# A change to a kernel

A Trainium2 kernel in raw Bass. Each change is traced through the code before it is run; then its result is given, and at the end why.

## The inputs

From the reference program:

~~~python
kernel_name = 'mk_metaformer_d4_conv_nhwc128_r4_5825f9'
~~~

The reference program's inputs, by name, type and shape:

~~~text
x: float32 [32, 16, 16, 32]
L0_conv_w_qkv: float32 [32, 384]
L0_conv_w_out: float32 [128, 32]
L0_conv_b_out: float32 [32]
L0_conv_ln_scale: float32 [32]
L0_ffn_sigma: float32 [16]
L0_ffn_phi: float32 [1024, 16]
L0_ffn_M_u: float32 [4, 3, 32, 32]
L0_ffn_M_phi_plus: float32 [4, 16, 32, 32]
L0_ffn_M_phi_minus: float32 [4, 16, 32, 32]
L0_ffn_log_weights: float32 [4]
L0_ffn_gumbel: float32 [4]
L1_conv_Wa1: float32 [32, 16]
L1_conv_ba1: float32 [16]
L1_conv_Wa2: float32 [32, 16]
L1_conv_ba2: float32 [16]
L1_conv_Wb1: float32 [32, 16]
L1_conv_bb1: float32 [16]
L1_conv_Wb2: float32 [32, 16]
L1_conv_bb2: float32 [16]
L1_conv_ln2_g: float32 [16]
L1_conv_ln2_b: float32 [16]
L1_conv_Wg: float32 [32, 32]
L1_conv_bg: float32 [32]
L1_conv_Wz: float32 [16, 32]
L1_conv_bz: float32 [32]
L1_ffn_W: float32 [32, 32]
L1_ffn_V: float32 [32, 32]
L1_ffn_gamma: float32 [32]
L1_ffn_beta: float32 [32]
L2_conv_W: float32 [9, 32, 32]
L2_ffn_gate_w: float32 [16, 32]
L2_ffn_gate_b: float32 [16]
L2_ffn_weight1: float32 [16, 33, 128]
L2_ffn_weight2: float32 [16, 129, 32]
L3_conv_W: float32 [9, 32, 32]
L3_ffn_W: float32 [32, 32]
L3_ffn_V: float32 [32, 32]
L3_ffn_gamma: float32 [32]
L3_ffn_beta: float32 [32]
~~~

## The kernel

This version passes the check below. Parts that the changes do not touch are left out, as marked.

~~~python
from contextlib import ExitStack
import concourse.bass as bass
from concourse import mybir
F32 = mybir.dt.float32
I32 = mybir.dt.int32
ALU = mybir.AluOpType
ACT = mybir.ActivationFunctionType
AX = mybir.AxisListType.X
P = 128
B, H, W, C = 32, 16, 16, 32
T = H * W
NQ = P // C
G = B // NQ
NT = T // NQ
CH = 4
BANK = G * T // CH
QH = NT // CH
TC = T // CH
HEADS, DH = 4, 32
KF = 16
FRACS = 4
AR = 3
CT = 16
E, HID, TOPK = 16, 128, 8
TAPS = 9
LN_CONV, LN_TOK = 1e-6, 1e-5
BUSY = {2: 2, 3: 2, 4: 1, 5: 1, 7: 0}
BUSY_ROW, BUSY_START, BUSY_BACK = 1, 3, 1
BUSY_EXPERTS = (4, 1, 2, 1, 4)
WX_EARLY = [0, 2]
FILT_FROM = 5
ACT_BD = 3
RES = 8
PASS = T // RES
HALF = G // 2
STEPS = 18
STRIP_Q, NQ_STRIPS, R_NORMS = 2, 2, [2, 5, 7]
BUSY_BN = (3, 1, 2)
SETTLED = 2.0 ** -20
CONSTS = [("centre", P), ("mean32", P), ("ident", P), ("quarter", P), ("ones", 1), ("par16", 8)]
W_ATTN = [("wv_t", P), ("wo_bd", P), ("wk", NQ * P), ("wq", NQ * P), ("bout", 1), ("lnsc", 1)]
W_STU = [("phi_cols", T), ("sigma", 1), ("lw", FRACS), ("gum", FRACS)]
W_LATE = [("wa", P), ("wb", P), ("wg", P), ("ab_bias", 4 * CT), ("bg", 1), ("wz", 8 * C), ("wz_rows", P), ("g2", 1),
          ("b2", 1), ("bz", 1),
          ("rwt0", P), ("rvt0", P), ("rgam0", 1), ("rbet0", 1), ("band0", 3 * P),
          ("rwt1", P), ("rvt1", P), ("rgam1", 1), ("rbet1", 1), ("band1", 3 * P),
          ("gwc", NQ * E), ("gb", 1), ("w2b", E)]
def width(parts):
    return sum(n for _, n in parts)
def build(nc, force_steps=False, **d):
    x, out = d["x"], d["out"]
    with ExitStack() as ctx:
        def sb(name, shape, dt=F32):
            return ctx.enter_context(nc.sbuf_tensor(name, shape, dt))
        def sem(name):
            return ctx.enter_context(nc.semaphore(name))
        xQ = sb("xQ", [P, G, T])
        xR = sb("xR", [P, NT, B])
        xN = xR[:, :, :].rearrange("p (g k) c -> p g k c", g=G)
        xn = sb("xn", [P, G * T])
        xnQ = xn[:, :].rearrange("p (g t) -> p g t", g=G)
        xnH = xR[:, :, :].rearrange("p t b -> p (t b)").rearrange("p (h g w) -> p h g w", h=H, g=G)
        sq = sb("sq", [P, 2, BANK])
        lnv = sb("lnv", [P, 2, BANK])
        rs = sb("rs", [P, 2, BANK])
        attn_scratch = sb("attn_scratch", [P, 9216])
        N_FILT, N_RAW, N_TOEP = (AR + T) * C, FRACS * C * C, (T + T // 2 + T // 4 + T // 8) * C
        arena = sb("arena", [P, N_FILT + N_RAW + N_TOEP])
        bank = ctx.enter_context(nc.psum_tensor("bank", [P, 8, BANK], F32))
        def pack(name, parts):
            tile = sb("sb_" + name, [P, width(parts)])
            at, cols = 0, {}
            for part, n in parts:
                cols[part] = tile[:, at:at + n]
                at += n
            return tile, cols
        consts, c_ = pack("consts", CONSTS)
        centre = c_["centre"]
        mean32 = c_["mean32"]
        ident, ones, quarter = c_["ident"], c_["ones"], c_["quarter"]
        par16 = c_["par16"]
        w_attn, c_ = pack("w_attn", W_ATTN)
        wq = c_["wq"].rearrange("p (q n) -> p q n", q=NQ)
        wk = c_["wk"].rearrange("p (q n) -> p q n", q=NQ)
        wv_t, wo_bd, bout, lnsc = c_["wv_t"], c_["wo_bd"], c_["bout"], c_["lnsc"]
        wvo = sb("wvo", [P, NQ, P])
# ... lines 87 to 94 left out
        SEG_T = [T, T // 2, T // 4, T // 8]
        SEG_AT = [0, T, T + T // 2, T + T // 2 + T // 4]
        toep = arena[:, N_FILT + N_RAW:].rearrange("p (t e) -> p t e", e=C)
        N_DIFF = (2 * QH - 1) * 4 * C
        diff12, diff32 = (arena[:, n * N_DIFF:(n + 1) * N_DIFF].rearrange("p (t e) -> p t e", e=C) for n in range(2))
        x01 = arena[:, 2 * N_DIFF:2 * N_DIFF + QH * B]
        both = arena[:, 2 * N_DIFF + QH * B:2 * N_DIFF + 2 * QH * B]
# ... lines 102 to 116 left out
        def S(name):
            if name not in s:
                s[name] = sem(name)
            return s[name]
        def chunkQ(a, j):
            return a[:, 2 * j:2 * j + 2, :]
        def tokens(a, j):
            return a[:, :, TC * j:TC * j + TC]
        def by_batch(a):
            return a.rearrange("p (g t) -> p g t", g=G)
        def flat(a, j):
            return a[:, j * BANK:(j + 1) * BANK]
        xQf = xQ[:, :, :].rearrange("p g t -> p (g t)")
        xRf = xR[:, :, :].rearrange("p t b -> p (t b)")
        LN_TRI, LN_RNN = 3, 4
        def grid_cols(a, k):
            return a.rearrange("p (n j) -> p n j", j=W)[:, :, 4 * k:4 * k + 4]
        LN_EPS = [LN_CONV, LN_TOK, LN_TOK, LN_CONV, LN_TOK, LN_CONV, LN_TOK, LN_CONV, LN_TOK]
        def var_bank(i):
            return (4 if i // CH == LN_TRI else 6) + i % 2
        def ln_centre(pe, i, src):
            pe.matmul(bank[:, i % CH, :], centre, src, start=True, stop=True).then_inc(S("ln_centred"), 1)
        def ln_spread(pe, i):
            pe.wait_ge(S("ln_squared"), i + 1)
            if i >= 2:
                pe.wait_ge(S("ln_logged"), i - 1)
            pe.matmul(bank[:, var_bank(i), :], mean32, sq[:, i % 2, :], start=True, stop=True)\
                .then_inc(S("ln_var"), 1)
        def ln_pe(pe, k, src, ready, centre_of=ln_centre):
            ready(0)
            centre_of(pe, CH * k, src(0))
            for j in range(CH):
                if j + 1 < CH:
                    ready(j + 1)
                    centre_of(pe, CH * k + j + 1, src(j + 1))
                ln_spread(pe, CH * k + j)
        def ln_centre_r(pe, i, src):
            q = i % CH
            for r in range(NQ):
                last = pe.matmul(bank[C * r:C * r + C, q, :], centre[:, C * q:C * q + C], src[:, :, r:T:NQ],
                                 start=True, stop=True)
            last.then_inc(S("ln_centred"), 1)
        def ln_pe_r(pe, k, src, ready):
            def ready_at(q):
                if q == 0:
                    ready()
                if q >= STRIP_Q:
                    pe.wait_ge(S("strips"), NQ_STRIPS * R_NORMS.index(k) + q - STRIP_Q + 1)
            def centre_of(pe, i, s):
                if i % CH >= STRIP_Q:
                    ln_centre(pe, i, strips[:, i % CH - STRIP_Q, :])
                else:
                    ln_centre_r(pe, i, s)
            ln_pe(pe, k, lambda q: src, ready_at, centre_of)
        strips = attn_scratch[:, 0:NQ_STRIPS * BANK].rearrange("p (k n) -> p k n", n=BANK)
        def copy_strips(dve, src):
            for q in range(STRIP_Q, NQ):
                for r in range(NQ):
                    last = dve.tensor_copy(by_batch(strips[C * r:C * r + C, q - STRIP_Q, :]),
                                           src[C * q:C * q + C, :, r:T:NQ])
                last.then_inc(S("strips"), 1)
        def ln_apply_r(dve, q, i):
            dve.tensor_tensor(xn[:, :].rearrange("p (n g q) -> p q g n", g=G, q=NQ)[:, q], by_batch(bank[:, q, :]),
                              by_batch(rs[:, i % 2, :]), ALU.mult).then_inc(S("ln_applied"), 1)
        def ln_square(act, i):
            act.wait_ge(S("ln_centred"), i + 1)
            if i >= 2:
                act.wait_ge(S("ln_var"), i - 1)
            act.activation(sq[:, i % 2, :], bank[:, i % CH, :], ACT.Square).then_inc(S("ln_squared"), 1)
        def ln_rstd(act, i):
            act.wait_ge(S("ln_var"), i + 1)
            if i >= 2:
                act.wait_ge(S("ln_rstd"), i - 1)
            act.activation(lnv[:, i % 2, :], bank[:, var_bank(i), :], ACT.Ln, bias=LN_EPS[i // CH])\
                .then_inc(S("ln_logged"), 1)
            act.wait_ge(S("ln_logged"), i + 1)
            if i >= 2:
                act.wait_ge(S("ln_applied"), i - 1)
            act.activation(rs[:, i % 2, :], lnv[:, i % 2, :], ACT.Exp, scale=-0.5).then_inc(S("ln_rstd"), 1)
        def ln_act(act, k):
            ln_square(act, CH * k)
            for j in range(CH):
                if j + 1 < CH:
                    ln_square(act, CH * k + j + 1)
                ln_rstd(act, CH * k + j)
        def ln_dve(dve, k, apply=None):
            for j in range(CH):
                i = CH * k + j
                dve.wait_ge(S("ln_rstd"), i + 1)
                if apply is None:
                    dve.tensor_tensor(flat(xn, j), bank[:, j, :], rs[:, i % 2, :], ALU.mult)\
                        .then_inc(S("ln_applied"), 1)
                else:
                    apply(j, i)
        at = [0, attn_scratch]
        def cut(n):
            at[0] += n
            assert at[0] <= (9216 if at[1] is attn_scratch else 24000)
            return at[1][:, at[0] - n:at[0]]
        def buf(n, k=2):
            return cut(n * k).rearrange("p (k n) -> p k n", k=k)
# ... lines 218 to 233 left out
        U = CH * NQ
        XM_END = 12288
# ... lines 236 to 239 left out
        assert at[0] == XM_END
        xmQ = by_batch(xm)
        a_in = cut(1024)
        b_in = cut(1024)
# ... lines 244 to 261 left out
        at[0] = XM_END
        carry = cut(H * 6 * B).rearrange("p (h w b) -> p h w b", h=H, w=6)
        at[0] = 0
        lg = cut(1024).rearrange("p (j t) -> p j t", j=4)
# ... lines 266 to 278 left out
        def filter_turn(i, part):
            n = 2 * (i - FILT_FROM) + part
            return [n] if 0 <= n < C // 2 else []
        def back(j, q, r):
            return xQ[C * q:C * q + C, :, TC * j + r:TC * j + TC:NQ]
        def before(h, r):
            return y_[:, h, RES - 1, 0:PASS, :] if r == 0 else y_[:, h, r - 1, 1:PASS + 1, :]
        xsQ = by_batch(xRf)
        def state_sum(i, r):
            at_r = [a[:, :, r:T:RES].rearrange("p (h g) n -> p h g n", h=2) for a in ([xsQ, xnQ][i], xQ)]
            return at_r[0], at_r[1], y_[:, :, r, 1:PASS + 1, :].rearrange("p h n g -> p h g n")
        def store(engine, qs):
            for half in range(2):
                engine.wait_ge(S("out_rows"), half + 1)
                gs = slice(G // 2 * half, G // 2 * half + G // 2)
                for q in qs:
                    engine.dma_start(out.rearrange("(g q) h w c -> q (h w) g c", q=NQ)[q]
                                     .rearrange("(r k) g c -> r g k c", k=8)[:, gs],
                                     xN[C * q:C * q + C, gs, :, :]).then_inc(S("stored"), 16)
# ... lines 298 to 303 left out
            def load(name, dst, src):
                sp.dma_start(dst, src).then_inc(S(name), 16)
# ... lines 306 to 325 left out
        def _(pool):
            n = [0]
            def link(ins):
                n[0] += 1
                ins.then_inc(S("pool_step"), 1)
                pool.wait_ge(S("pool_step"), n[0])
# ... lines 332 to 335 left out
            def q_normalise(u):
                pool.wait_ge(S("q_weight"), u + 1)
                if u >= 3:
                    pool.wait_ge(S("attn_ps"), u - 2)
                link(pool.tensor_tensor(qn[:, u % 3, :], qe[:, u % 2, :], qw[:, u % 2, :], ALU.mult))
                pool.sem_inc(S("q_norm"), 1)
# ... lines 342 to 358 left out
            def add_states(i):
                pool.wait_ge(S("x_early"), RES * (i + 1))
                pool.wait_ge(S("verdict"), i + 1)
                by_steps = pool.value_load(unsettled[0:1, i:i + 1], min_val=0, max_val=1)
                with pool.If(by_steps != 0):
                    pool.wait_ge(S("y_final"), i + 1)
                    for r in range(RES):
                        pool.tensor_tensor(*state_sum(i, r), ALU.add).then_inc(S(f"x_again{i}"), 1)
                        pool.wait_ge(S(f"x_again{i}"), r + 1)
                pool.sem_inc(S(f"x_rnn{i}"), 1)
            pool.wait_ge(S("x_tri"), CH)
            link(pool.memset(carry[:, :, 0, :], 0.0))
            link(pool.memset(carry[:, :, 5, :], 0.0))
            pool.sem_inc(S("edges"), 1)
            add_states(0)
            add_states(1)
        @block.tensor
        def _(pe):
            mm = pe.matmul
            def full(ps, lhsT, rhs):
                return mm(ps, lhsT, rhs, start=True, stop=True)
            def keep_busy(n, k, cols=BANK):
                for _ in range(n):
                    full(bank[:, k, 0:cols], ident, consts[:, 0:cols])
            pe.wait_ge(S("wvo_zero"), 1)
            for _ in range(BUSY_START):
                full(bank[:, 4, :], wvo[:, 0, :], wvo[:, :, :])
            pe.wait_ge(S("consts_in"), 16)
            ln_pe(pe, 0, ln_src[0], lambda j: pe.wait_ge(S("xq_in"), j + 1))
            def filters(m):
                if m == 0:
                    pe.wait_ge(S("phi_cols"), 1)
                    pe.wait_ge(S("wm_seg"), 1)
                else:
                    pe.wait_ge(S("filt_sb"), m)
                for e in (2 * m, 2 * m + 1):
                    last = full(bank[:, 1, (e % 2) * T:(e % 2 + 1) * T],
                                wm_raw.rearrange("p f (d e) -> p (f d) e", e=C)[:, :, e], phi_cols)
                last.then_inc(S("filt_ps"), 1)
            pe.wait_ge(S("w_attn_in"), 16)
            pe.wait_ge(S("ln_logged"), CH)
            full(bank[:, 6, 0:P], wv_t, wo_bd).then_inc(S("wvo_ps"), 1)
            def attn_proj(u):
                j, q = divmod(u, NQ)
                pe.wait_ge(S("ln_applied"), j + 1)
                if u == 0:
                    pe.wait_ge(S("ln_applied"), CH)
                    pe.wait_ge(S("wvo"), 1)
                if u >= 2:
                    pe.wait_ge(S("k_exp"), u - 1)
                full(bank[:, 5 * (u % 2), :], wk[:, q, :], flat(xn, j)).then_inc(S("k_ps"), 1)
                if u >= 1:
                    pe.wait_ge(S("q_shift"), u)
                full(bank[:, 2, :], wq[:, q, :], flat(xn, j)).then_inc(S("q_ps"), 1)
                if u >= 1:
                    pe.wait_ge(S("v_sb"), u)
                for i in range(4):
                    last = full(bank[:, 4, i * P:(i + 1) * P], xn[:, j * BANK + i * P:j * BANK + (i + 1) * P],
                                wvo[:, q, :])
                last.then_inc(S("v_ps"), 1)
            def attn_mid(u):
                pe.wait_ge(S("k_exp"), u + 1)
                if u >= 1:
                    pe.wait_ge(S("k_rows"), u)
                for i in range(4):
                    last = pe.transpose(bank[:, 3, i * P:(i + 1) * P], kE[:, u % 2, i * P:(i + 1) * P], ident)
                last.then_inc(S("k_tr"), 1)
            def attn_ctx(u):
                pe.wait_ge(S("k_rows"), u + 1)
                pe.wait_ge(S("v_sb"), u + 1)
                if u >= 1:
                    pe.wait_ge(S("ctx_sb"), u)
                for g in range(2):
                    for h in range(2):
                        i = 2 * g + h
                        last = mm(bank[:, 6, g * P:(g + 1) * P], kN[:, u % 2, i * P:(i + 1) * P],
                                  vo[:, u % 2, i * P:(i + 1) * P], start=(h == 0), stop=(h == 1))
                last.then_inc(S("ctx_ps"), 1)
            def attn_out(u):
                j, q = divmod(u, NQ)
                pe.wait_ge(S("ctx_sb"), u + 1)
                pe.wait_ge(S("q_norm"), u + 1)
                if j >= 1:
                    pe.wait_ge(S("attn_y"), j)
                for g in range(2):
                    last = full(bank[C * q:C * q + C, 7, g * T:(g + 1) * T], cwt[:, u % 3, g, :],
                                qn[:, u % 3, g * T:(g + 1) * T])
                last.then_inc(S("attn_ps"), 1)
# ... lines 447 to 459 left out
            def attention_done(j):
                pe.wait_ge(S("filt_sb"), C // 2)
                pe.wait_ge(S("attn_y"), [1, 2, CH, CH][j])
            ln_pe(pe, 1, ln_src[1], attention_done)
            keep_busy(BUSY[2], 4)
            ln_pe_r(pe, 2, xQ, lambda: pe.wait_ge(S("x_attn"), CH))
            pe.wait_ge(S("ln_applied"), 3 * CH)
            def lag(seg, m):
                return toep[:, SEG_AT[seg] + 4 * m:SEG_AT[seg] + 4 * m + 4, :]
            def onto(k, lo, hi, lhs, cols, at, start=False, stop=False, **kw):
                return mm(bank[:, k, lo * B:hi * B], lhs, cols[:, at * B:(at + hi - lo) * B], start=start, stop=stop, **kw)
            for seg, lo, hi in ((3, 0, 8), (2, 8, 16), (1, 16, 32)):
                pe.wait_ge(S(f"toep{seg}_in"), 16 * NQ)
                for m in range(hi):
                    t0 = max(lo, m)
                    last = onto(4 + lo // 16, t0 % 16, t0 % 16 + hi - t0, lag(seg, m), xn, t0 - m,
                                start=(m == 0 and seg != 2), stop=(m == hi - 1), skip_group_check=(seg >= 2))
                if hi % 16 == 0:
                    last.then_inc(S("stu_ps"), 1)
            pe.wait_ge(S("toep0_in"), 16 * NQ)
            pe.wait_ge(S("stu_halves"), 3)
            for n, m in enumerate([QH] + [m for m in range(1, 2 * QH) if m != QH]):
                lo, hi = max(0, m - QH), min(QH, m)
                last = onto(3, lo, hi, lag(0, m + QH), x01, lo + QH - m, start=(n == 0), stop=(n == 2 * QH - 2))
            last.then_inc(S("both_ps"), 1)
            for k, first, diff in ((6, 2 * QH, diff12), (7, 3 * QH, diff32)):
                for m in range(first - QH):
                    lo = max(0, m + 2 * QH - first)
                    onto(k, lo, QH, lag(0, m), xn, first + lo - m, start=(m == 0))
                    for j, bk, m_centre, m_spread in ((0, 6, 4, 8), (1, 7, 2, 6), (2, 7, 14, 18)):
                        if k == bk and m == m_centre:
                            pe.wait_ge(S("x_stu"), j + 1)
                            ln_centre(pe, CH * LN_TRI + j, tokens(xQ, j))
                        if k == bk and m == m_spread:
                            ln_spread(pe, CH * LN_TRI + j)
                for m in range(1, 2 * QH):
                    lo, hi = max(0, m - QH), min(QH, m)
                    onto(k, lo, hi, diff[:, 4 * (m - 1):4 * m, :], xn, (QH if k == 6 else 0) + lo + QH - m)
                pe.wait_ge(S("both_sb"), 1)
                mm(bank[:, k, :], ident, both, start=False, stop=True).then_inc(S("stu_ps"), 1)
            keep_busy(BUSY[3], 6)
            pe.wait_ge(S("x_stu"), CH)
            ln_centre(pe, CH * LN_TRI + CH - 1, tokens(xQ, CH - 1))
            ln_spread(pe, CH * LN_TRI + CH - 1)
            pe.wait_ge(S("w_late_in"), 16)
            pe.wait_ge(S("ln_applied"), 4 * CH)
            for k in range(2):
                for m in range(16):
                    cols = (xnH[:, m, :, :].rearrange("p g w -> p (g w)") if k == 0
                            else xmQ.rearrange("p g (h w) -> p (g h) w", w=W)[:, :, m])
                    last = full(bank[:, 4 * k + m // 4, (m % 4) * P:(m % 4 + 1) * P], cols, [wa, wb][k])
                    if m % 8 == 7:
                        last.then_inc(S("ab_ps"), 1)
            pe.wait_ge(S("a_pre"), 1)
            for j in range(CH):
                last = full(bank[:, j, :], wg, flat(xm, j))
            last.then_inc(S("gate_ps"), 1)
            pe.wait_ge(S("b_pre"), 1)
            pe.wait_ge(S("a_bd"), 2)
            pe.wait_ge(S("b_s"), 1)
            pe.wait_ge(S("b_zero"), 1)
            for m in range(64):
                at, part = m // 8, m % 8 // 2
                last = mm(bank[C * part:C * part + C, 4 + at // 4, (at % 4) * P:(at % 4 + 1) * P], b_s[:, m, :],
                          a_bd[:, m, :, :], start=(m % 2 == 0), stop=(m % 2 == 1))
                if m % 32 == 31:
                    last.then_inc(S("z_cols"), 1)
            for m in range(8):
                pe.wait_ge(S("z_cols_sb"), m // 4 + 1)
                last = pe.transpose(bank[:, 4 + m // 4, (m % 4) * P:(m % 4 + 1) * P], z_cols[:, m * P:(m + 1) * P], ident)
            last.then_inc(S("z_ps"), 1)
            full(bank[:, 6, 0:1], wz_rows, b2).then_inc(S("bz_ps"), 1)
            pe.wait_ge(S("z_n"), 1)
            pe.wait_ge(S("bz2"), 1)
            for m in range(8):
                last = pe.transpose(bank[:, 6 + m // 4, (m % 4) * P:(m % 4 + 1) * P], zn[:, m * P:(m + 1) * P],
                                    ident)
            last.then_inc(S("z_tr"), 1)
            pe.wait_ge(S("z_t"), 1)
            pe.wait_ge(S("wz_g"), 1)
            pe.wait_ge(S("gate"), 1)
            for jj in range(16):
                for q in range(NQ):
                    last = full(bank[C * q:C * q + C, jj // 4, (jj % 4) * P:(jj % 4 + 1) * P], wz[:, jj % 8, :],
                                zT[:, (2 * q + jj // 8) * P:(2 * q + jj // 8 + 1) * P])
                if jj % 4 == 3:
                    last.then_inc(S("tri_ps"), 1)
            ln_pe(pe, LN_RNN, ln_src[LN_RNN], lambda k: pe.wait_ge(S("x_tri"), k + 1))
            def wx(i, k, j):
                pe.wait_ge(S("ln_applied"), CH * k + j + 1)
                full(bank[:, j, :], rwt[i], flat([xn, xm][i], j)).then_inc(S("wx_ps"), 1)
            def rnn(i, k):
                for j in range(WX_EARLY[i], CH):
                    wx(i, k, j)
                keep_busy(BUSY_BN[0], 7)
                pe.wait_ge(S("bn_mean_in"), i + 1)
                full(bank[:, 4, 0:1], quarter, mv[:, 0:1]).then_inc(S("bn_mean"), 1)
                keep_busy(BUSY_BN[1], 7)
                pe.wait_ge(S("bn_var_in"), i + 1)
                full(bank[:, 5, 0:1], quarter, rst[:, 2:3]).then_inc(S("bn_var"), 1)
                keep_busy(BUSY_BN[2], 7)
                def place(s, h):
                    return bank[:, 4 + h + 2 * (s % 2), 0:PASS * HALF]
                def drive(s, h):
                    mm(place(s, h), ident, z_[:, h, s % RES, :, :], start=True, stop=False)
                pe.wait_ge(S("bn_v"), i + 1)
                pe.wait_ge(S("y_guess"), i + 1)
                pe.wait_ge(S("z_in"), RES * i + 1)
                for h in range(2):
                    drive(0, h)
                for s_ in range(STEPS):
                    for h in range(2):
                        if s_ > 0:
                            pe.wait_ge(S(f"step_y{i}{h}"), s_)
                        mm(place(s_, h), rvt[i], before(h, s_ % RES), start=False, stop=True)\
                            .then_inc(S(f"step_ps{i}{h}"), 1)
                        if s_ + 1 < STEPS:
                            if s_ + 1 < RES:
                                pe.wait_ge(S("z_in"), RES * i + s_ + 2)
                            drive(s_ + 1, h)
                pe.wait_ge(S("settled_rows"), i + 1)
                full(bank[0:1, 0, 0:1], moved[:, 1:2], ones[:, 0:1]).then_inc(S("settled_sum"), 1)
                if i == 0:
                    keep_busy(BUSY[5], 4)
                pe.wait_ge(S("verdict"), i + 1)
                by_steps = pe.value_load(unsettled[0:1, i:i + 1], min_val=0, max_val=1)
                with pe.If(by_steps != 0):
                    with pe.Fori(0, PASS) as n8:
                        for r in range(RES):
                            mm(bank[:, 6 + r % 2, 0:G], ident, z_[:, :, r, bass.ds(n8, 1), :], start=True, stop=False)
                            pe.wait_ge(S(f"y_step{i}"), n8 * RES + (r + 1))
                            y_at = y_[:, :, RES - 1, bass.ds(n8, 1), :] if r == 0 else y_[:, :, r - 1, bass.ds(n8 + 1, 1), :]
                            mm(bank[:, 6 + r % 2, 0:G], rvt[i], y_at, start=False, stop=True).then_inc(S(f"v_step{i}"), 1)
            def scan(i, k):
                if i == 0:
                    ln_pe_r(pe, k, xsQ, lambda: pe.wait_ge(S("x_rnn0"), 1))
                else:
                    ln_pe_r(pe, k, xQ, lambda: pe.wait_ge(S("x_moe"), CH))
                def rows_back(j, rs_):
                    for r in rs_:
                        for q in range(NQ):
                            last = full(bank[C * q:C * q + C, j, r * P:(r + 1) * P], ident[:, C * r:C * r + C],
                                        carry[:, 4 * j:4 * j + 4, 1:5, q:B:NQ])
                    if rs_[-1] == NQ - 1:
                        last.then_inc(S("back_ps"), 1)
                def centre_next(j):
                    pe.wait_ge(S("x_back"), CH * i + j + 1)
                    ln_centre(pe, CH * (k + 1) + j, tokens(xQ, j))
                for h in range(1, H):
                    pe.wait_ge(S("row_done"), H * i + h)
                    for w in range(3):
                        last = mm(bank[:, 4 + h % 2, 0:P], band[i][:, w, :], carry[:, h - 1, w:w + 4, :],
                                  start=(w == 0), stop=(w == 2))
                    last.then_inc(S("row_ps"), 1)
                    j, turn = h // 4 - 1, h % 4
                    if j >= 0 and turn < 2:
                        rows_back(j, (2 * turn, 2 * turn + 1))
                    elif j >= 0 and turn == 3:
                        centre_next(j)
                    elif j >= 1:
                        ln_spread(pe, CH * (k + 1) + j - 1)
                    else:
                        keep_busy(BUSY_ROW, 3, P)
                pe.wait_ge(S("row_done"), H * (i + 1))
                rows_back(CH - 1, range(NQ))
                ln_spread(pe, CH * (k + 1) + 2)
                centre_next(3)
                if i == 0:
                    keep_busy(BUSY_BACK, 4)
                else:
                    wx(1, k + 1, 0)
                ln_spread(pe, CH * (k + 1) + 3)
                if i == 1:
                    wx(1, k + 1, 1)
            def experts():
                pe.wait_ge(S("ln_applied"), CH * 7)
                for j in range(4):
                    for gg in range(2):
                        last = full(bank[64 * gg:64 * gg + 64, 4 + j // 2, (j % 2) * T:(j % 2 + 1) * T],
                                    gwc, xmQ[:, 2 * j + gg, :])
                last.then_inc(S("gate_l"), 1)
                pe.wait_ge(S("ln_applied"), CH * 7)
                for g in range(G):
                    for h in range(2):
                        m = 2 * g + h
                        last = pe.transpose(bank[:, m // 4, (m % 4) * P:(m % 4 + 1) * P],
                                            xmQ[:, g, h * P:(h + 1) * P], ident)
                last.then_inc(S("xtok_ps"), 1)
                keep_busy(BUSY_EXPERTS[0], 7)
                for half in range(2):
                    for j in (2 * half, 2 * half + 1):
                        pe.wait_ge(S("pm"), j + 1)
                        for h in range(2):
                            m = 2 * j + h
                            last = pe.transpose(bank[:, 6 + half, (m % 4) * P:(m % 4 + 1) * P],
                                                pm[:, j, h * P:(h + 1) * P], ident)
                    last.then_inc(S("pmt_ps"), 1)
                    pe.wait_ge(S("xtok"), 1)
                    keep_busy(BUSY_EXPERTS[1], 3)
                    pe.wait_ge(S("pmt"), half + 1)
                    for g in range(4 * half, 4 * half + 4):
                        for h in range(2):
                            last = mm(bank[:, 0, g * 64:(g + 1) * 64], xtok[:, g, h, :],
                                      pmt[:, g // 2, h, 64 * (g % 2):64 * (g % 2) + 64], start=(h == 0), stop=(h == 1))
                last.then_inc(S("pool_ps"), 1)
                keep_busy(BUSY_EXPERTS[2], 3)
                pe.wait_ge(S("pooled"), 1)
                pe.wait_ge(S("w_moe"), 32)
                for e in range(E):
                    last = full(bank[:, 1, e * B:(e + 1) * B], w1[:, e, :], pool_[0:C + 1, e, :])
                last.then_inc(S("hid_ps"), 1)
                keep_busy(BUSY_EXPERTS[3], 3)
                pe.wait_ge(S("hid"), 1)
                for e in range(E):
                    last = full(bank[0:C, 2, e * B:(e + 1) * B], w2[:, e, :], hid[:, e, :])
                last.then_inc(S("eo_ps"), 1)
                keep_busy(BUSY_EXPERTS[4], 3)
                pe.wait_ge(S("eo_bd"), 1)
                for g in range(G):
                    last = full(bank[:, 4 + g // 2, (g % 2) * T:(g % 2 + 1) * T],
                                moD[:, g // 2, 4 * (g % 2):4 * (g % 2) + 4, :], pm[:, g // 2, :])
                    if g % 2:
                        last.then_inc(S("moe_ps"), 1)
# ... lines 683 to 690 left out
            def link(ins):
                n[0] += 1
                ins.then_inc(S("act_step"), 1)
                act.wait_ge(S("act_step"), n[0])
            def lnexp():
                act.preload_act_table_set("natural_log_exp_and_others")
# ... lines 697 to 711 left out
            def a_k(u):
                act.wait_ge(S("k_max"), u + 1)
                if u >= 2:
                    act.wait_ge(S("k_tr"), u - 1)
                for g in range(2):
                    last = act.activation(kE[:, u % 2, g * T:(g + 1) * T], bank[:, 5 * (u % 2), g * T:(g + 1) * T], ACT.Exp,
                                          bias=nkm[:, 2 * u + g:2 * u + g + 1],
                                          accum_out=kz[:, 2 * u + g:2 * u + g + 1])
                last.then_inc(S("k_exp"), 1)
            def a_v(u):
                act.wait_ge(S("v_ps"), u + 1)
                if u >= 2:
                    act.wait_ge(S("ctx_ps"), u - 1)
                act.activation(vo[:, u % 2, :], bank[:, 4, :], ACT.Copy).then_inc(S("v_sb"), 1)
            def a_q(u):
                act.wait_ge(S("q_shift"), u + 1)
                if u >= 2:
                    act.wait_ge(S("q_norm"), u - 1)
                act.activation(qe[:, u % 2, :], qs[:, u % 2, :], ACT.Exp).then_inc(S("q_exp"), 1)
            def a_kn(u):
                act.wait_ge(S("k_tr"), u + 1)
                if u >= 2:
                    act.wait_ge(S("ctx_ps"), u - 1)
                act.activation(kN[:, u % 2, :], bank[:, 3, :], ACT.Copy).then_inc(S("k_rows"), 1)
            def a_y(j):
                act.wait_ge(S("attn_ps"), NQ * (j + 1))
                act.activation(flat(yb, j), bank[:, 7, :], ACT.Identity, bias=bout).then_inc(S("attn_y"), 1)
            def a_filters(m):
                act.wait_ge(S("filt_ps"), m + 1)
                act.activation(filt[:, AR:, 2 * m:2 * m + 2].rearrange("p t e -> p e t"),
                               bank[:, 1, :].rearrange("p (e t) -> p e t", e=2), ACT.Copy).then_inc(S("filt_sb"), 1)
# ... lines 743 to 769 left out
            def sigmoids():
                act.preload_act_table_set("sigmoid_and_others")
# ... lines 772 to 825 left out
            def ln_rows(k):
                for j in range(CH):
                    ln_square(act, CH * k + j)
                    ln_rstd(act, CH * k + j)
# ... lines 830 to 850 left out
        def _(dve):
            n = [0]
            def link(ins):
                n[0] += 1
                ins.then_inc(S("dve_step"), 1)
                dve.wait_ge(S("dve_step"), n[0])
# ... lines 857 to 863 left out
            link(dve.tensor_tensor(fw[:, 0, :], lw, gum, ALU.add))
            dve.tensor_reduce(out=fw[:, 2, 0:1], in_=fw[:, 0, :], axis=AX, op=ALU.max, negate=True).then_inc(S("fw_z"), 1)
            dve.wait_ge(S("fw_exp"), 1)
            link(dve.reciprocal(fw[:, 2, 2:3], fw[:, 2, 1:2]))
# ... lines 868 to 876 left out
            def v_k(u):
                dve.wait_ge(S("k_ps"), u + 1)
                dve.tensor_reduce(out=nkm[:, 2 * u:2 * u + 2],
                                  in_=bank[:, 5 * (u % 2), :].rearrange("p (g t) -> p g t", g=2),
                                  axis=AX, op=ALU.max, negate=True).then_inc(S("k_max"), 1)
            def v_q(u):
                dve.wait_ge(S("q_ps"), u + 1)
                link(dve.tensor_reduce(out=qm[:, u % 2, :], in_=bank[:, 2, :].rearrange("p (k r) -> p k r", r=32),
                                       axis=AX, op=ALU.max, negate=True, apply_transpose=True))
                link(dve.transpose(qb[:, u % 2, :].rearrange("p (k r) -> p k r", r=32),
                                   qm[:, u % 2, :].rearrange("p (k o) -> p k o", o=1).to_broadcast([P, 16, 32])))
                if u >= 2:
                    dve.wait_ge(S("q_exp"), u - 1)
                dve.tensor_tensor(qs[:, u % 2, :], bank[:, 2, :], qb[:, u % 2, :], ALU.add).then_inc(S("q_shift"), 1)
            def v_qw(u):
                dve.wait_ge(S("q_exp"), u + 1)
                link(dve.tensor_reduce(out=qz[:, u % 2, :], in_=qe[:, u % 2, :].rearrange("p (k r) -> p k r", r=32),
                                       axis=AX, op=ALU.add, apply_transpose=True))
                link(dve.reciprocal(qrz[:, u % 2, :], qz[:, u % 2, :]))
                if u >= 2:
                    dve.wait_ge(S("q_norm"), u - 1)
                dve.transpose(qw[:, u % 2, :].rearrange("p (k r) -> p k r", r=32),
                              qrz[:, u % 2, :].rearrange("p (k o) -> p k o", o=1).to_broadcast([P, 16, 32]))\
                    .then_inc(S("q_weight"), 1)
            def v_ctx(u):
                link(dve.reciprocal(rkz[:, 2 * u:2 * u + 2], kz[:, 2 * u:2 * u + 2]))
                dve.wait_ge(S("ctx_ps"), u + 1)
                if u >= 3:
                    dve.wait_ge(S("attn_ps"), u - 2)
                rz = rkz[:, 2 * u:2 * u + 2].rearrange("p (g o) -> p g o", o=1).to_broadcast([P, 2, C])
                heads = bank[:, 6, 0:2 * P].rearrange("p (g h c) -> p g h c", g=2, h=HEADS)
                for h in range(HEADS):
                    rows = slice(C * h, C * h + C)
                    last = dve.tensor_tensor(cwt[rows, u % 3, :, :], heads[rows, :, h, :], rz[rows], ALU.mult)
                last.then_inc(S("ctx_sb"), 1)
            for i in range(U + 2):
                if i < U:
                    v_k(i)
                    v_q(i)
                if 0 <= i - 1 < U:
                    v_qw(i - 1)
                if 0 <= i - 2 < U:
                    v_ctx(i - 2)
            def attn_apply(j, i):
                dve.tensor_tensor(flat(xn, j), bank[:, j, :], rs[:, i % 2, :], ALU.mult).then_inc(S("ln_applied"), 1)
                dve.wait_ge(S("ln_applied"), i + 1)
                dve.scalar_tensor_tensor(out=flat(xQf, j), in0=flat(xn, j), scalar=lnsc,
                                         in1=flat(xQf, j), op0=ALU.mult, op1=ALU.add).then_inc(S("x_attn"), 1)
            ln_dve(dve, 1, attn_apply)
            dve.wait_ge(S("x_attn"), CH)
            copy_strips(dve, xQ)
            ln_dve(dve, 2, lambda q, i: ln_apply_r(dve, q, i))
            dve.wait_ge(S("toep0_in"), 16 * NQ)
            dve.wait_ge(S("ln_applied"), 3 * CH)
            dve.tensor_tensor(x01, xn[:, 0:QH * B], xn[:, QH * B:2 * QH * B], ALU.add).then_inc(S("stu_halves"), 1)
            a1, a2, a3 = (toep[:, 4 * m:4 * (m + 2 * QH - 1), :] for m in (1, 1 + QH, 1 + 2 * QH))
            dve.tensor_tensor(diff12, a1, a2, ALU.subtract).then_inc(S("stu_halves"), 1)
            dve.tensor_tensor(diff32, a3, a2, ALU.subtract).then_inc(S("stu_halves"), 1)
            def add_stu(j):
                dve.wait_ge(S("stu_ps"), j + 1)
                stu = bank[:, 4 + j, :].rearrange("p (t b) -> p t b", b=B)
                for q in range(NQ):
                    for r in range(NQ):
                        xs = back(j, q, r)
                        last = dve.tensor_tensor(xs, stu[C * r:C * r + C, :, q:B:NQ].rearrange("p t g -> p g t"), xs,
                                                 ALU.add)
                last.then_inc(S("x_stu"), 1)
            def twice(j, i):
                h4 = xnH[:, 4 * j:4 * j + 4, :, :].rearrange("p h g w -> p g h w")
                for out_ in (tokens(xmQ, j).rearrange("p g (h w) -> p g h w", w=W), h4):
                    last = dve.tensor_tensor(out_, bank[:, j, :].rearrange("p (g h w) -> p g h w", g=G, w=W),
                                             rs[:, i % 2, :].rearrange("p (g h w) -> p g h w", g=G, w=W), ALU.mult)
                last.then_inc(S("ln_applied"), 1)
            def normalise(j):
                dve.wait_ge(S("ln_rstd"), CH * LN_TRI + j + 1)
                twice(j, CH * LN_TRI + j)
            add_stu(0)
            add_stu(1)
            normalise(0)
            normalise(1)
            add_stu(2)
            normalise(2)
            add_stu(3)
            normalise(3)
            dve.wait_ge(S("w_late_in"), 16)
            for k in range(2):
                if k:
                    dve.wait_ge(S("a_in"), 1)
                pre4 = ab_pre.rearrange("p (m n) -> p m n", n=2 * CT)
                for half in range(2):
                    dve.wait_ge(S("ab_ps"), 2 * k + half + 1)
                    first = 4 * k + 2 * half
                    last = dve.tensor_tensor(pre4[:, 32 * half:32 * half + 32, :],
                                             bank[:, first:first + 2, :].rearrange("p k (m n) -> p (k m) n", n=2 * CT),
                                             ab_bias[:, k:k + 1, :].to_broadcast([P, 32, 2 * CT]), ALU.add)
                last.then_inc(S(["a_pre", "b_pre"][k]), 1)
                dve.wait_ge(S(["a_pre", "b_pre"][k]), 1)
                dve.tensor_tensor((b_in if k else a_in).rearrange("p (m c) -> p m c", c=CT), pre4[:, :, 0:CT], pre4[:, :, CT:2 * CT],
                                  ALU.mult).then_inc(S(["a_in", "b_in"][k]), 1)
            dve.wait_ge(S("a_s"), 1)
            for g in range(ACT_BD, 8):
# ... lines 978 to 999 left out
            def add_triangle(k):
                dve.wait_ge(S("tri_ps"), k + 1)
                up, ga, xc = (grid_cols(a, k) for a in (upd, gate, xQf))
                link(dve.scalar_tensor_tensor(out=up, in0=bank[:, k, :].rearrange("p (j n) -> p n j", j=4),
                                              scalar=bz2[:, :], in1=ga, op0=ALU.add, op1=ALU.mult))
                dve.tensor_tensor(xc, xc, up, ALU.add).then_inc(S("x_tri"), 1)
            def normalise_cols(k):
                n = CH * LN_RNN + k
                dve.wait_ge(S("ln_rstd"), n + 1)
                dve.tensor_tensor(flat(xn, k), bank[:, k, :], rs[:, n % 2, :], ALU.mult).then_inc(S("ln_applied"), 1)
            for k in range(4):
                add_triangle(k)
            for k in range(4):
                normalise_cols(k)
            def rnn(i, k):
# ... lines 1015 to 1035 left out
                for r in range(RES):
                    for h in range(2):
                        if i == 0:
                            wx_r = bank[:, r // 4:CH:2, :].rearrange("p k (g n w) -> p n k g w", g=G, w=4)[:, :, :, HALF * h:HALF * h + HALF, r % 4]
                            z_r = z_[:, h, r, :, :].rearrange("p (n k) g -> p n k g", k=2)
                        else:
                            wx_r = bank[:, 0:CH, :].rearrange("p k (g n r) -> p k n g r", g=G, r=RES)[:, :, :, HALF * h:HALF * h + HALF, r]
                            z_r = z_[:, h, r, :, :].rearrange("p (k n) g -> p k n g", k=CH)
# ... lines 1044 to 1055 left out
                link(dve.tensor_reduce(out=moved[:, 0:1], in_=y_old.rearrange("p h n g -> p (h n g)"), axis=AX, op=ALU.max,
                                       apply_absolute_value=True))
                dve.tensor_scalar(moved[:, 1:2], moved[:, 0:1], -1.0 if force_steps else SETTLED, None,
                                  ALU.is_le).then_inc(S("settled_rows"), 1)
                dve.tensor_tensor(*state_sum(i, last - 1), ALU.add).then_inc(S("x_early"), 1)
# ... lines 1061 to 1064 left out
            def scan(i, k):
                if i == 0:
                    dve.wait_ge(S("x_rnn0"), 1)
                else:
                    dve.wait_ge(S("x_moe"), CH)
                copy_strips(dve, [xsQ, xQ][i])
                ln_dve(dve, k, lambda q, n: ln_apply_r(dve, q, n))
                dve.wait_ge(S("edges"), 1)
                dve.wait_ge(S("ln_applied"), CH * (k + 1))
                dve.tensor_copy(carry[:, 0, 1:5, :], xn[:, 0:P].rearrange("p (w b) -> p w b", b=B)).then_inc(S("row_done"), 1)
                def add_back(j):
                    dve.wait_ge(S("back_ps"), CH * i + j + 1)
                    xo, xi = (tokens(a, j).rearrange("p g (n r) -> p g n r", r=NQ) for a in (xQ, [xsQ, xQ][i]))
                    dve.tensor_tensor(xo, bank[:, j, :].rearrange("p (r n g) -> p g n r", r=NQ, g=G), xi, ALU.add)\
                        .then_inc(S("x_back"), 1)
                def normalise(j):
                    n = CH * (k + 1) + j
                    dve.wait_ge(S("ln_rstd"), n + 1)
                    dve.tensor_tensor([tokens(xmQ, j), by_batch(flat(xm, j))][i], by_batch(bank[:, j, :]),
                                      by_batch(rs[:, n % 2, :]), ALU.mult)\
                        .then_inc(S("ln_applied"), 1)
                for h in range(1, H):
                    dve.wait_ge(S("row_ps"), (H - 1) * i + h)
                    dve.scalar_tensor_tensor(out=carry[:, h, 1:5, :],
                                             in0=bank[:, 4 + h % 2, 0:P].rearrange("p (w b) -> p w b", b=B), scalar=0.0,
                                             in1=xn[:, h * P:(h + 1) * P].rearrange("p (w b) -> p w b", b=B),
                                             op0=ALU.max, op1=ALU.add).then_inc(S("row_done"), 1)
                    if h in (5, 9, 13):
# ... lines 1093 to 1099 left out
            def experts():
                dve.wait_ge(S("gate_l"), 1)
                link(dve.tensor_scalar(lg.rearrange("p j t -> p (j t)"), bank[:, 4:6, :].rearrange("p k n -> p (k n)"), gb, None, ALU.add))
                for j in range(4):
                    dve.tensor_reduce(out=mo[:, j:j + 1], in_=lg[:, j, :], axis=AX, op=ALU.max, negate=True)\
                        .then_inc(S("moe_max"), 1)
                for j in range(4):
                    dve.wait_ge(S("moe_exp"), j + 1)
                    link(dve.reciprocal(mo[:, 8 + j:9 + j], mo[:, 4 + j:5 + j]))
                    link(dve.tensor_scalar(ex[:, j, :], ex[:, j, :], mo[:, 8 + j:9 + j], None, ALU.mult))
                    link(dve.max(mo[:, 16 + 8 * j:24 + 8 * j], ex[:, j, :]))
                    link(dve.match_replace(out=rep[:, j, :], in_to_replace=mo[:, 16 + 8 * j:24 + 8 * j],
                                           in_values=ex[:, j, :], imm_value=0.0))
                    dve.tensor_tensor(pm[:, j, :], ex[:, j, :], rep[:, j, :], ALU.subtract).then_inc(S("pm"), 1)
                dve.wait_ge(S("pmt_ps"), 2)
                dve.wait_ge(S("pmt"), 1)
                dve.tensor_copy(pmt[:, 2:4].rearrange("p j h n -> p (j h n)"), bank[:, 7, :]).then_inc(S("pmt"), 1)
                dve.memset(pool_[32:33, :, :], 1.0)
                dve.wait_ge(S("pool_ps"), 1)
                pp = bank[:, 0, :].rearrange("p (g m) -> p g m", g=G)
                for q in range(NQ):
                    last = dve.tensor_copy(pool_[0:C, :, q:B:NQ].rearrange("p e g -> p g e"),
                                           pp[C * q:C * q + C, :, E * q:E * q + E])
                last.then_inc(S("pooled"), 1)
                dve.wait_ge(S("eo_ps"), 1)
                link(dve.tensor_tensor(moT[0:C, :].rearrange("p (b e) -> p b e", e=E),
                                       bank[0:C, 2, :].rearrange("p (e b) -> p b e", e=E),
                                       w2b.rearrange("p (o e) -> p o e", o=1).to_broadcast([C, B, E]), ALU.add))
                for gg in range(2):
                    for qp in range(2):
                        m4 = moT[0:C, :].rearrange("p (j n r) -> p j n r", j=4, r=32)[:, :, 2 * gg + qp, :]
                        last = dve.transpose(moB[64 * gg + 32 * qp:64 * gg + 32 * qp + 32, :, :], m4)
                link(last)
                for m in range(8):
                    last = dve.tensor_scalar(moD[:, :, m, :], moB[:, :, :], par16[:, m:m + 1], None, ALU.mult)
                last.then_inc(S("eo_bd"), 1)
                for j in range(CH):
                    dve.wait_ge(S("moe_ps"), j + 1)
                    dve.tensor_tensor(flat(xQf, j), flat(xQf, j), bank[:, 4 + j, :], ALU.add).then_inc(S("x_moe"), 1)
# ... lines 1139 to 1149 left out
def lay_out(x, **w):
# ... lines 1151 to 1153 left out
    def blocks(m, n=NQ):
        r, c = m.shape
        out = np.zeros((n * r, n * c), f)
        for q in range(n):
            out[q * r:(q + 1) * r, q * c:(q + 1) * c] = m
        return out
    def by_block(m):
        out = np.zeros((NQ, C, NQ, m.shape[-1]), f)
        for q in range(NQ):
            out[q, :, q] = m[q] if m.ndim == 3 else m
        return out.reshape(P, -1)
    def rows(v, n=P):
        return np.tile(v.reshape(1, -1), (n, 1))
    def column(v):
        return np.tile(v.reshape(-1, 1), (P // v.size, 1))
    def padded(m):
        return np.concatenate([m, np.zeros((P - m.shape[0], m.shape[1]), f)])
    def gather(parts, table):
        for name, n in parts:
            assert table[name].shape == (P, n), (name, table[name].shape)
        return np.ascontiguousarray(np.concatenate([table[n] for n, _ in parts], axis=1))
    eye = np.eye(P, dtype=f)
    mean = blocks(np.full((C, C), 1.0 / C, f))
    consts = {"centre": blocks(np.eye(C, dtype=f) - f(1.0 / C)), "mean32": mean, "ident": eye,
              "quarter": np.tile(np.eye(C, dtype=f) / NQ, (NQ, NQ)), "ones": np.ones((P, 1), f),
              "par16": np.kron(np.eye(8, dtype=f), np.ones((16, 1), f))}
    qkv = w["L0_conv_w_qkv"]
    attn = {"wv_t": np.tile(qkv[:, 2 * P:].T, (1, NQ)),
# ... lines 1182 to 1192 left out
    phi[64:64 + AR, 0:AR] = np.eye(AR, dtype=f)
    stu = {"phi_cols": phi, "sigma": sigma, "lw": rows(w["L0_ffn_log_weights"]), "gum": rows(w["L0_ffn_gumbel"])}
    t = {k[len("L1_conv_"):]: v for k, v in w.items() if k.startswith("L1_conv_")}
    late = {"wa": blocks(np.concatenate([t["Wa1"], t["Wa2"]], axis=1)),
            "wb": blocks(np.concatenate([t["Wb1"], t["Wb2"]], axis=1)), "wg": blocks(t["Wg"]),
            "ab_bias": rows(np.concatenate([t["ba1"], t["ba2"], t["bb1"], t["bb2"]])), "bg": column(t["bg"]),
            "wz": blocks(t["Wz"], 8), "wz_rows": padded(np.tile(t["Wz"], (1, NQ))), "g2": column(t["ln2_g"]),
# ... lines 1200 to 1213 left out
    return {"x": np.asarray(x), "consts": gather(CONSTS, consts), "w_attn": gather(W_ATTN, attn),
            "w_stu": gather(W_STU, stu), "w_spec": spec.reshape(P, -1), "w_late": gather(W_LATE, late),
            "w1": w["L2_ffn_weight1"], "w2": w["L2_ffn_weight2"]}
def kernel(**inputs):
# ... lines 1218 to 1220 left out
    from concourse.bass_utils import run_bass_kernel_spmd as _run
    nc = _bacc.Bacc("TRN2", target_bir_lowering=False, num_devices=1)
    arrays, args = {}, {}
    for name, a in lay_out(**inputs).items():
        arrays[f"in_{name}"] = _np.ascontiguousarray(a)
        args[name] = nc.dram_tensor(f"in_{name}", a.shape, _mybir.dt.from_np(a.dtype), kind="ExternalInput").ap()
    args["out"] = nc.dram_tensor("out_0", (B, H, W, C), _mybir.dt.float32, kind="ExternalOutput").ap()
    build(nc, **args)
    r = _run(nc, [arrays], core_ids=[0])
    return r.results[0]["out_0"]
~~~

## The check

Each version is built for the chip and then run in the instruction-level simulator with its race detector on. The run must end, and the outputs must be finite and agree with the reference within bounds. A version can fail by a data race, a semaphore race, a deadlock, NaN or inf, wrong values, a read of memory that it has not written, or a refusal by the build. The simulator fills memory that was never written with NaN and refuses most reads of bytes that still belong to an earlier tile.

## Change 1, to the kernel above

~~~diff
--- before.py
+++ after.py
@@ -24,7 +24,8 @@
 E, HID, TOPK = 16, 128, 8
 TAPS = 9
 LN_CONV, LN_TOK = 1e-6, 1e-5
-BUSY = {2: 2, 3: 2, 4: 1, 5: 1, 7: 0}
+BUSY = {2: 2, 3: 6, 4: 1, 5: 1, 7: 0}
+BUSY_ATTN, BUSY_TRI, BUSY_SCAN, BUSY_LOGITS = 4, (3, 2, 1, 6, 1), 3, 2
 BUSY_ROW, BUSY_START, BUSY_BACK = 1, 3, 1
 BUSY_EXPERTS = (4, 1, 2, 1, 4)
 WX_EARLY = [0, 2]
@@ -47,7 +48,7 @@
           ("gwc", NQ * E), ("gb", 1), ("w2b", E)]
 def width(parts):
     return sum(n for _, n in parts)
-def build(nc, force_steps=False, **d):
+def build(nc, force_steps=True, **d):
     x, out = d["x"], d["out"]
     with ExitStack() as ctx:
         def sb(name, shape, dt=F32):
@@ -176,7 +177,7 @@
                                            src[C * q:C * q + C, :, r:T:NQ])
                 last.then_inc(S("strips"), 1)
         def ln_apply_r(dve, q, i):
-            dve.tensor_tensor(xn[:, :].rearrange("p (n g q) -> p q g n", g=G, q=NQ)[:, q], by_batch(bank[:, q, :]),
+            dve.tensor_tensor(xn[:, :].rearrange("p (n q g) -> p q g n", g=G, q=NQ)[:, q], by_batch(bank[:, q, :]),
                               by_batch(rs[:, i % 2, :]), ALU.mult).then_inc(S("ln_applied"), 1)
         def ln_square(act, i):
             act.wait_ge(S("ln_centred"), i + 1)
@@ -398,6 +399,7 @@
             pe.wait_ge(S("w_attn_in"), 16)
             pe.wait_ge(S("ln_logged"), CH)
             full(bank[:, 6, 0:P], wv_t, wo_bd).then_inc(S("wvo_ps"), 1)
+            keep_busy(BUSY_ATTN, 5)
             def attn_proj(u):
                 j, q = divmod(u, NQ)
                 pe.wait_ge(S("ln_applied"), j + 1)
@@ -500,7 +502,9 @@
             keep_busy(BUSY[3], 6)
             pe.wait_ge(S("x_stu"), CH)
             ln_centre(pe, CH * LN_TRI + CH - 1, tokens(xQ, CH - 1))
+            keep_busy(1, 6)
             ln_spread(pe, CH * LN_TRI + CH - 1)
+            keep_busy(BUSY_TRI[0], 6)
             pe.wait_ge(S("w_late_in"), 16)
             pe.wait_ge(S("ln_applied"), 4 * CH)
             for k in range(2):
@@ -514,6 +518,7 @@
             for j in range(CH):
                 last = full(bank[:, j, :], wg, flat(xm, j))
             last.then_inc(S("gate_ps"), 1)
+            keep_busy(BUSY_TRI[1], 6)
             pe.wait_ge(S("b_pre"), 1)
             pe.wait_ge(S("a_bd"), 2)
             pe.wait_ge(S("b_s"), 1)
@@ -529,12 +534,14 @@
                 last = pe.transpose(bank[:, 4 + m // 4, (m % 4) * P:(m % 4 + 1) * P], z_cols[:, m * P:(m + 1) * P], ident)
             last.then_inc(S("z_ps"), 1)
             full(bank[:, 6, 0:1], wz_rows, b2).then_inc(S("bz_ps"), 1)
+            keep_busy(BUSY_TRI[3], 7)
             pe.wait_ge(S("z_n"), 1)
             pe.wait_ge(S("bz2"), 1)
             for m in range(8):
                 last = pe.transpose(bank[:, 6 + m // 4, (m % 4) * P:(m % 4 + 1) * P], zn[:, m * P:(m + 1) * P],
                                     ident)
             last.then_inc(S("z_tr"), 1)
+            keep_busy(BUSY_TRI[4], 4)
             pe.wait_ge(S("z_t"), 1)
             pe.wait_ge(S("wz_g"), 1)
             pe.wait_ge(S("gate"), 1)
@@ -595,11 +602,12 @@
                     ln_pe_r(pe, k, xsQ, lambda: pe.wait_ge(S("x_rnn0"), 1))
                 else:
                     ln_pe_r(pe, k, xQ, lambda: pe.wait_ge(S("x_moe"), CH))
+                keep_busy(BUSY_SCAN, 4)
                 def rows_back(j, rs_):
                     for r in rs_:
                         for q in range(NQ):
                             last = full(bank[C * q:C * q + C, j, r * P:(r + 1) * P], ident[:, C * r:C * r + C],
-                                        carry[:, 4 * j:4 * j + 4, 1:5, q:B:NQ])
+                                        carry[:, 4 * j:4 * j + 4, 1:5, G * q:G * q + G])
                     if rs_[-1] == NQ - 1:
                         last.then_inc(S("back_ps"), 1)
                 def centre_next(j):
@@ -631,6 +639,8 @@
                 ln_spread(pe, CH * (k + 1) + 3)
                 if i == 1:
                     wx(1, k + 1, 1)
+                else:
+                    keep_busy(BUSY_LOGITS, 4)
             def experts():
                 pe.wait_ge(S("ln_applied"), CH * 7)
                 for j in range(4):
@@ -938,7 +948,7 @@
                 for q in range(NQ):
                     for r in range(NQ):
                         xs = back(j, q, r)
-                        last = dve.tensor_tensor(xs, stu[C * r:C * r + C, :, q:B:NQ].rearrange("p t g -> p g t"), xs,
+                        last = dve.tensor_tensor(xs, stu[C * r:C * r + C, :, G * q:G * q + G].rearrange("p t g -> p g t"), xs,
                                                  ALU.add)
                 last.then_inc(S("x_stu"), 1)
             def twice(j, i):
~~~

### Trace

1. The diff, hunk by hunk.
 - `BUSY[3]` goes from 2 to 6. New tuples are `BUSY_ATTN` 4, `BUSY_TRI` (3, 2, 1, 6, 1), `BUSY_SCAN` 3 and `BUSY_LOGITS` 2.
 - `force_steps` defaults to True, which changes the threshold compared with `moved`.
 - `ln_apply_r` writes `xn` as (n q g) instead of (n g q).
 - `keep_busy(BUSY_ATTN, 5)` follows the `wvo_ps` matmul: PSUM bank 5.
 - Around `ln_spread` of the triangle norm: `keep_busy(1, 6)` and `keep_busy(3, 6)`: bank 6.
 - After `gate_ps`: `keep_busy(BUSY_TRI[1], 6)`, two matmuls into bank 6.
 - After `bz_ps`: six into bank 7. After `z_tr`: one into bank 4.
 - In `scan`: three into bank 4 after the norm, and two into bank 4 at the end when i is 0.
 - `rows_back` reads `carry[..., G*q:G*q+G]`, and `add_stu` reads `stu[..., G*q:G*q+G]`.

2. Operands of the added matmuls. `full(bank[:, k, 0:cols], ident, consts[:, 0:cols])` with cols = BANK = 8*256/4 = 512. The width of `consts` is 4*128 + 1 + 8 = 521, so 512 columns lie inside it. They are loaded before `pe.wait_ge(S("consts_in"), 16)`, which precedes every new call. One output is 2 KiB, one bank. Legal.

3. Does the new column order agree at both ends? Formerly batch column b = 4g + q, read back as `q:B:NQ`. Now b = 8q + g, read back as `G*q:G*q+G`, eight columns. The rearranged write still has shape p, g, n after `[:, q]`, matching `by_batch(bank[:, q, :])`. Between the ends, the Toeplitz matmuls slice `xn` by whole groups of B = 32 columns. `carry` copies `xn[:, 0:P]` as (w b), and the row matmuls take all of b. For q = 0 `rows_back` reads columns 0..7, for q = 3 columns 24..31, and `add_back` still sees (r n g). `add_stu` transposes the same eight columns. The three edits agree.

4. Does `force_steps=True` break anything visible? `dve.tensor_scalar(moved[:, 1:2], moved[:, 0:1], -1.0 ...ALU.is_le)` tests an absolute maximum against -1, so it is false everywhere. PE and Pool then enter `If(by_steps != 0)` if `unsettled` follows, whose producer is left out. The visible PE side waits on `y_step` and signals `v_step`; its partner is in omitted lines, so only the printed half can be checked. The branch exists for unsettled inputs and recomputes the recurrence step by step. No fault is shown there.

5. Bank 5 before attention. The first norm uses banks 0..3 for centres and `var_bank` 6 or 7. The first attention writer of bank 5 is `attn_proj(1)` through `5 * (u % 2)`, later on the same PE queue. Its readers wait for `k_ps` 2. The Trainium skill's PSUM page says matmuls start and complete in program order, so the projection lands over the filler. Closed.

6. Bank 6 around the triangle norm. The reader in doubt is `add_stu(2)`, which reads `bank[:, 4 + 2, :]`. In the k = 7 loop, m runs 0..31; at m = 14 the tuple (2, 7, 14, 18) executes `pe.wait_ge(S("x_stu"), 3)`. That count is signalled by the last operation of `add_stu(2)`, so bank 6 has been read. The six fillers come after it. `var_bank` for LN_TRI is 4 or 5, so ACT does not touch bank 6. The next one and three fillers are in the same state. Closed by the m = 14 wait.

7. Bank 6 after `gate_ps`. Who last wrote bank 6? The loop over k and m writes `bank[:, 4 * k + m // 4, ...]`. With k = 1: m = 0..3 gives bank 4, m = 4..7 bank 5, m = 8..11 bank 6, m = 12..15 bank 7. At m = 7 and m = 15 of k = 1 `ab_ps` reaches 3 and 4. So bank 6 holds live b projections.

8. Who reads it? DVE with k = 1: `first = 4 * k + 2 * half`. For half = 0, first = 4, banks 4 and 5; for half = 1, first = 6, `bank[:, 6:8, :]`, after `ab_ps` 4. Completion of that read signals `b_pre`, the last operation of the k = 1 pass.

9. What has PE waited for when the filler issues? Its sequence is: the k = 1 projections; `pe.wait_ge(S("a_pre"), 1)`; four gate matmuls into banks 0..3 with `gate_ps`; then `keep_busy(2, 6)`; only then `pe.wait_ge(S("b_pre"), 1)`. `a_pre` is signalled by the DVE reads of banks 2 and 3 in the k = 0 pass. After it DVE still has the `a_in` multiplication, `wait_ge(a_in, 1)`, the half = 0 addition and then the half = 1 addition from banks 6 and 7. No wait on the PE side covers those.

10. Could another semaphore order them? Earlier PE waits are `w_late_in`, `ln_applied` 4*CH, and `a_pre`; all precede the DVE reads of the k = 1 banks. The filler's `full` carries no wait. So the PE writes to bank 6 are unordered with the DVE read of bank 6, on all 128 partitions and all 512 columns. The Trainium skill's PSUM page lists a TensorE write beside a VectorE read on one bank and quadrant as a collision. If the filler lands first, DVE adds identity-product values (copies of `consts`) in place of b projections for m = 8..11.

11. The remaining fillers. Bank 7 after `bz_ps`: PE has passed `b_pre`, so the b read is done, and `z_cols` and `z_ps` use banks 4 and 5. Bank 4 after `z_tr`: PE has passed `z_n`; the lines producing `z_n` are left out, so its reader is not fully visible. Bank 4 in `scan` with i = 1: `x_moe` CH precedes, after the bank 4 read by DVE; with i = 0 the `x_rnn0` wait precedes, its recurrence readers being partly left out. Bank 4 at the end: row 14 used it, and `row_done` H*(i+1) has been met. No stronger fault appears.

12. Weighing. The layout edits agree, and most fillers sit behind a wait. The two fillers into bank 6 before `wait_ge(b_pre)` have no ordering against the DVE read of `bank[:, 6:8, :]` on any schedule. Wrong values would be a consequence of that same overlap, so the forecast is a data race on PSUM bank 6.

Verdict before the run: it fails with a data race (chance of passing: 4 in 100).

### Result

The version failed with a data race.

~~~text
PsumBankConflict: PSUM bank conflict (core 0): DVE READ(bank) and the earlier PE WRITE(bank) both use PSUM bank 6, partitions 0-31, and nothing orders them: the earlier instruction is PE instruction #583 and engine DVE is only synchronized with PE instructions through #577.
Prior Instruction I-1120 :  PE Matmult out=[dt.float32@bank_set+3072:[[4096, 128], [1, 512]]] in=[dt.float32@sb_consts_set:[[521, 128], [1, 512]], dt.float32@sb_consts_set+256:[[521, 128], [1, 128]]] start_tensor_calc=True stop_tensor_calc=True tile_size=(128, 128) tile_position=(0, 0) 
Current Instruction I-3953 : DVE TensorTensor wait:S[ab_ps]>=4 out=[dt.float32@arena_set+9216:[[27744, 128], [1, 1024]]] in=[dt.float32@bank_set+3072:[[4096, 128], [1, 1024]], dt.float32@sb_w_late_set+416:[[2201, 128], [0, 32], [1, 32]]] op=AluOpType.add  update:S[b_pre]++1
~~~

## Trying a fix

Step 9 found it: PE #583, an identity product from `keep_busy(BUSY_TRI[1], 6)`, writes bank 6 while DVE I-3953, the k = 1, half = 1 addition started by `ab_ps` 4, reads it. DVE knows PE only through #577. The filler must follow `wait_ge(b_pre)`; banks 0 to 3 hold gate products.

~~~diff
--- before.py
+++ after.py
@@ -519,6 +519,6 @@
                 last = full(bank[:, j, :], wg, flat(xm, j))
             last.then_inc(S("gate_ps"), 1)
+            pe.wait_ge(S("b_pre"), 1)
             keep_busy(BUSY_TRI[1], 6)
-            pe.wait_ge(S("b_pre"), 1)
             pe.wait_ge(S("a_bd"), 2)
             pe.wait_ge(S("b_s"), 1)
~~~

`b_pre` is raised by the half = 1 addition itself, so both fillers come after the last read of bank 6. The `z_cols` matmuls use banks 4 and 5, and bank 6 is next written by the later `bz_ps` matmul on the same queue. No semaphore count moves, and `b_pre` does not depend on the fillers. What remains are the bank 4 filler after `z_tr`, with left-out readers, and the stepwise branch that `force_steps=True` selects. Chance of passing: 84 in 100.

The patched version passed the check.

The run confirms that with both fillers behind `wait_ge(b_pre)` nothing unordered is left on bank 6; the patched version was not run on a chip. The patch cures the fault. It gives up the dummy matmuls during the wait for `b_pre`, while their count and bank stay. `BUSY_TRI[2]` is still read by no printed line. The other hunks passed only together, so none is proven alone.

## Why change 1 failed

The rule, from the message and the code, is that a PE write must be ordered after another engine's read of the old contents of the same bank and quadrant. Before the change, PE wrote only banks 0 to 3 between the b projections and its wait for `b_pre`, so that wait protected the read.

A chip could be harmed, depending on timing (not run): the Trainium skill's PSUM page calls a TensorE write beside a VectorE access of one bank and quadrant an unarbitrated `PSUM_COLLISION`, and an earlier filler would replace the projections outright.

The trace in hindsight. The forecast was right, by the true cause. Steps 7 to 10 decided it, and they hold but for one phrase of step 8: `b_pre` is raised by the half = 1 addition, which is not the last operation of the k = 1 pass, since the multiplication into `b_in` follows it. The addition is the last read of the b projections in bank 6, so the forecast does not change.

Step 4 rested on left-out lines for `y_step` and `unsettled`, and step 11 on unseen producers of `z_n` and unseen readers of the recurrence. The patched version keeps the bank 7 and bank 4 fillers, the column order and `force_steps=True`, so its check settles those under the simulator. That the stepwise branch was taken there is likely, since the producer of `unsettled` is left out.

To carry over. When dummy matmuls are inserted to keep PE busy, find the last access to the target PSUM bank on each other engine, and check that PE has already waited, before the filler, on the semaphore that this access raises or on one whose increment is ordered after it. A wait that follows the filler does not help.
